# A change to a kernel

A Trainium2 kernel in raw Bass. Each change is traced through the code before it is run; then its result is given, and at the end why.

## The inputs

The reference program's inputs, by name, type and shape:

~~~text
x: float32 [6250, 512]
src: int32 [106250]
dst: int32 [106250]
L0_gnn_W1: float32 [512, 512]
L0_gnn_a_src1: float32 [8, 64]
L0_gnn_a_dst1: float32 [8, 64]
L0_gnn_b1: float32 [512]
L0_gnn_g1: float32 [512]
L0_gnn_beta1: float32 [512]
L0_gnn_W2: float32 [512, 512]
L0_gnn_a_src2: float32 [1, 512]
L0_gnn_a_dst2: float32 [1, 512]
L0_gnn_b2: float32 [512]
L0_gnn_g2: float32 [512]
L0_gnn_beta2: float32 [512]
L0_ffn_gate_w: float32 [8, 512]
L0_ffn_w1: float32 [8, 512, 128]
L0_ffn_b1: float32 [8, 128]
L0_ffn_w2: float32 [8, 128, 512]
L0_ffn_b2: float32 [8, 512]
L0_ffn_sw1: float32 [512, 512]
L0_ffn_sb1: float32 [512]
L0_ffn_sw2: float32 [512, 512]
L0_ffn_sb2: float32 [512]
~~~

## The kernel

This version passes the check below. Parts that the changes do not touch are left out, as marked.

~~~python
from contextlib import ExitStack
import concourse.bass as bass
from concourse import mybir
ALU = mybir.AluOpType
ACT = mybir.ActivationFunctionType
AX = mybir.AxisListType
F32 = mybir.dt.float32
I32 = mybir.dt.int32
BF16 = mybir.dt.bfloat16
P = 128
D = 512
KT = D // P
EPS = 1e-5
SLOPE = 0.2
MAGIC_MINUS = float(0x5F3759DF - (1 << 31) - (1 << 22))
OUTSIDE = 30000.0
class Steps:
    def __init__(self, eng, sem, base=0):
        self.eng, self.sem, self.base, self.n = eng, sem, base, 0
    def link(self, ins):
        self.n += 1
        ins.then_inc(self.sem, 1)
        self.eng.wait_ge(self.sem, self.base + self.n)
def need(eng, sem, n):
    if not isinstance(n, int) or n > 0:
        eng.wait_ge(sem, n)
def gnn_ffn(nc, x, src, dst, W1, a_src1, a_dst1, b1, g1, beta1, W2, a_src2, a_dst2, b2, g2, beta2,
            gate_w, w1, fb1, w2, fb2, sw1, sb1, sw2, sb2, out):
    N = x.shape[0]
    E = src.shape[0]
    H = a_src1.shape[0]
    C = D // H
    NE = gate_w.shape[0]
    NT = -(-N // P)
    LAST = N - (NT - 1) * P
# ... lines 36 to 42 stand in the diff
    FG = 3
    assert NCH < CH and LAST > 0 and C * H == D and NE == 8
    with ExitStack() as ctx:
        def sb(name, shape, dt=F32):
            return ctx.enter_context(nc.sbuf_tensor(name, shape, dt))
        def sem(name):
            return ctx.enter_context(nc.semaphore(name))
        banks = [ctx.enter_context(nc.psum_tensor(f"bank{i}", [P, 512], F32)) for i in range(8)]
        acc_ps, nodes_ps, tr_ps, dense_ps, hid0_ps, hid1_ps, crep_ps, small_ps = banks
        edge_tab = nc.dram_tensor("edge_tab", (CH, 2 * P), F32).ap()
        rel_tab = nc.dram_tensor("rel_tab", (VG * P, P), BF16).ap()
        h_tab = [nc.dram_tensor(f"h_tab{i}", (N, RW), F32).ap() for i in (1, 2)]
        x1_tab = nc.dram_tensor("x1_tab", (N, D), F32).ap()
        acc_tab = nc.dram_tensor("acc_tab", (NT * P, RW), F32).ap()
        ident = sb("ident", [P, P])
        iota_n = sb("iota_n", [P, P])
        iota_p = sb("iota_p", [P, 1])
        ones = sb("ones", [P, P])
        zero_b = sb("zero_b", [P, 512], BF16)
        less = sb("less", [P, NE, NE])
        relN = sb("relN", [P, VG * P])
        srcT = sb("srcT", [P, VG * P], I32)
        quad_tile = sb("quad_tile", [1, QG * P], I32)
        q_end = sb("q_end", [P, NT + 2], I32)
        Wc = [sb("W1s", [P, KT, D]), sb("W2s", [P, KT, D])]
        WA = [sb("WA1", [P, KT, 16]), sb("WA2", [P, KT, 16])]
        vecs = sb("vecs", [P, 6, D])
        sw1_s = sb("sw1_s", [P, KT, D])
        w1_s = sb("w1_s", [P, KT, NE, P])
        sw2_s = sb("sw2_s", [P, KT, D])
        w2_s = sb("w2_s", [P, NE, D])
        gateT = sb("gateT", [P, KT, NE])
        hb = sb("hb", [P, 12])
        b2c = sb("b2c", [NE + 1, D])
        sel = sb("sel", [NE + 1, NE, P])
        AS = sb("AS", [P, NT, 8])
        AD = sb("AD", [P, NT, 8])
        NRb = sb("NRb", [P, NT, 3, 16], BF16)
        ES = sb("ES", [P, NT, 8])
        amax = sb("amax", [P, 8])
        amaxp = sb("amaxp", [P, 8])
        stats = sb("stats", [P, NT, 2])
        sm = sb("sm", [P, 32])
        bn = sb("bn", [P, 6])
        def tile_rows(tab, t, n=P):
            return tab[bass.ds(t * P, n), :] if n == P else tab[(NT - 1) * P:N, :]
        def setup_stage():
            dstage = ctx_stage.enter_context(nc.sbuf_tensor("dstage", [P, CG * P], I32))
            sstage = ctx_stage.enter_context(nc.sbuf_tensor("sstage", [P, CG * P], I32))
            et = ctx_stage.enter_context(nc.sbuf_tensor("et", [P, CG, 2 * P], F32))
            vt = ctx_stage.enter_context(nc.sbuf_tensor("vt", [P, VG, 2 * P], F32))
            cnt = ctx_stage.enter_context(nc.sbuf_tensor("cnt", [P, 64], F32))
            f = [ctx_stage.enter_context(nc.sbuf_tensor(f"f{i}", [P, 64], F32)) for i in range(8)]
            n_i = [ctx_stage.enter_context(nc.sbuf_tensor(f"n{i}", [P, 64], I32)) for i in range(4)]
# ... lines 97 to 112 left out
            s_pads, s_edges, s_const, s_et, s_etout = (sem(n) for n in (
                "edge_pads_set", "edges_loaded", "constants_made", "edge_table_made", "edge_table_stored"))
            s_w, s_dve, s_cnt, s_cntps, s_vidx, s_vg, s_rel, s_relout, s_tr, s_trc, s_wt = (sem(n) for n in (
# ... lines 116 to 118 left out
            s_tile = sem("visit_tiles_known")
            s_ab = sem("attention_vectors_loaded")
# ... lines 121 to 126 left out
            with nc.Block() as block:
                @block.sync
                def _(sp):
# ... lines 130 to 148 left out
                        sp.dma_start(vecs[:, i, :], a.rearrange("(a k) -> a k", a=1).to_broadcast([P, D])).then_inc(s_w, 16)
                    sp.wait_ge(s_w, 16 * (12 + NVEC))
                    sp.wait_ge(s_ab, 16 * 6)
                @block.gpsimd
                def _(pool):
                    nc.gpsimd.memset(ones[:], 1.0).then_inc(s_const, 1)
                    nc.gpsimd.memset(zero_b[:], 0.0).then_inc(s_const, 1)
                    nc.gpsimd.iota(iota_n[:], pattern=[[-1, P]], base=0, channel_multiplier=0, allow_small_or_imprecise_dtypes=True).then_inc(s_const, 1)
                    nc.gpsimd.iota(iota_p[:], pattern=[[0, 1]], base=0, channel_multiplier=1, allow_small_or_imprecise_dtypes=True).then_inc(s_const, 1)
                    nc.gpsimd.iota(vnum[:], pattern=[[P, VG]], base=0, channel_multiplier=1, allow_small_or_imprecise_dtypes=True).then_inc(s_const, 1)
                    pool.wait_ge(s_const, 5)
                    nc.gpsimd.affine_select(out=ident[:], in_=ones[:], compare_op=ALU.is_equal, fill=0.0, base=0, pattern=[[1, P]], channel_multiplier=-1).then_inc(s_const, 1)
                    nc.gpsimd.affine_select(out=sel[:], in_=ones[0:NE + 1, :].rearrange("p (a k) -> p a k", a=1).to_broadcast([NE + 1, NE, P]), compare_op=ALU.is_equal, fill=0.0, base=0, pattern=[[1, NE], [0, P]], channel_multiplier=-1).then_inc(s_const, 1)
                    nc.gpsimd.affine_select(out=less[:], in_=ones[:, 0:NE * NE].rearrange("p (a k) -> p a k", a=NE), compare_op=ALU.is_gt, fill=0.0, base=0, pattern=[[1, NE], [-1, NE]], channel_multiplier=0).then_inc(s_const, 1)
                    pool.wait_ge(s_etout, 16)
                    pool.wait_ge(s_vidx, 1)
                    for k in range(VG):
                        nc.gpsimd.indirect_dma_start(vt[:, k, :], None, edge_tab, bass.IndirectOffsetOnAxis(ap=vt_ci[:, k:k + 1], axis=0)).then_inc(s_vg, 16)
                @block.vector
                def _(dve):
                    st = Steps(dve, s_dve)
                    v = nc.vector
                    v.memset(dstage[:], int(OUTSIDE)).then_inc(s_pads, 1)
                    v.memset(sstage[:], 0).then_inc(s_pads, 1)
                    dve.wait_ge(s_edges, 64)
                    df = et[:, :, 0:P]
                    v.tensor_copy(et[:, :, P:2 * P], sstage[:].rearrange("p (c k) -> p c k", k=P)).then_inc(s_et, 1)
                    st.link(v.tensor_copy(df, dstage[:].rearrange("p (c k) -> p c k", k=P)))
                    dve.sem_inc(s_et, 1)
                    for t in range(1, NT + 1):
                        v.tensor_scalar(junk[:].rearrange("p (c k) -> p c k", k=P), df, float(P * t), 0.0, ALU.is_lt, ALU.add, accum_out=cnt[:, t:t + 1]).then_inc(s_cnt, 1)
                        dve.wait_ge(s_cnt, t)
                    v.memset(cnt[:, 0:1], 0.0).then_inc(s_cnt, 1)
                    dve.wait_ge(s_cntps, 1)
                    first, c0, last_, c1, nvis, nquad, qe, dd = f
                    T1 = NT + 1
                    st.link(v.tensor_copy(first[:, 0:T1], small_ps[:, 0:T1]))
                    st.link(v.tensor_copy(n_i[0][:, 0:T1], first[:, 0:T1]))
                    st.link(v.tensor_scalar(last_[:, 0:NT], first[:, 1:T1], -1.0, None, ALU.add))
                    st.link(v.tensor_copy(n_i[1][:, 0:NT], last_[:, 0:NT]))
                    st.link(v.tensor_single_scalar(n_i[2][:, 0:T1], n_i[0][:, 0:T1], 7, ALU.arith_shift_right))
                    st.link(v.tensor_single_scalar(n_i[3][:, 0:NT], n_i[1][:, 0:NT], 7, ALU.arith_shift_right))
                    st.link(v.tensor_copy(c0[:, 0:T1], n_i[2][:, 0:T1]))
                    st.link(v.tensor_copy(c1[:, 0:NT], n_i[3][:, 0:NT]))
                    st.link(v.tensor_tensor(nvis[:, 0:NT], c1[:, 0:NT], c0[:, 0:NT], ALU.subtract))
                    st.link(v.tensor_scalar(nvis[:, 0:NT], nvis[:, 0:NT], 1.0, 1.0, ALU.add, ALU.max))
                    st.link(v.tensor_scalar(nvis[:, 0:NT], nvis[:, 0:NT], 3.0, None, ALU.add))
                    st.link(v.tensor_copy(n_i[0][:, 0:NT], nvis[:, 0:NT]))
                    st.link(v.tensor_single_scalar(n_i[1][:, 0:NT], n_i[0][:, 0:NT], 2, ALU.arith_shift_right))
                    st.link(v.tensor_copy(nquad[:, 0:NT], n_i[1][:, 0:NT]))
# ... lines 199 to 209 stand in the diff
                    st.link(v.tensor_tensor(big3[:, :, 0:NT - 1], vnum[:, 0:QG].rearrange("p (v a) -> p v a", a=1).to_broadcast([P, QG, NT - 1]),
                                            qe[:, 1:NT].rearrange("p (a t) -> p a t", a=1).to_broadcast([P, QG, NT - 1]), ALU.is_ge))
                    st.link(v.tensor_reduce(qt[:], big3[:, :, 0:NT - 1], AX.X, ALU.add))
                    dve.wait_ge(s_const, 6)
                    for k in range(QG):
                        v.tensor_scalar(qdiag[:, k * P:(k + 1) * P], ident[:], qt[:, k:k + 1], None, ALU.mult).then_inc(s_tile, 1)
                    st.link(v.tensor_scalar(qe[:, 0:T1], qe[:, 0:T1], 4.0, None, ALU.mult))
                    st.link(v.tensor_tensor(dd[:, 0:NT], c0[:, 0:NT], qe[:, 0:NT], ALU.subtract))
                    st.link(v.tensor_tensor(nvis[:, 1:NT], dd[:, 1:NT], dd[:, 0:NT - 1], ALU.subtract))
                    vb = vnum[:].rearrange("p (v a) -> p v a", a=1).to_broadcast([P, VG, NT - 1])
                    qb = qe[:, 1:NT].rearrange("p (a t) -> p a t", a=1).to_broadcast([P, VG, NT - 1])
                    db = nvis[:, 1:NT].rearrange("p (a t) -> p a t", a=1).to_broadcast([P, VG, NT - 1])
                    st.link(v.tensor_tensor(big[:, :, 0:NT - 1], vb, qb, ALU.is_ge))
                    st.link(v.tensor_reduce(vt_t[:], big[:, :, 0:NT - 1], AX.X, ALU.add))
                    st.link(v.tensor_tensor(big2[:, :, 0:NT - 1], big[:, :, 0:NT - 1], db, ALU.mult))
                    st.link(v.tensor_reduce(vt_c[:], big2[:, :, 0:NT - 1], AX.X, ALU.add))
                    st.link(v.tensor_tensor(vt_c[:], vt_c[:], vnum[:], ALU.add))
                    st.link(v.tensor_scalar(vt_c[:], vt_c[:], 0.0, float(NCH), ALU.max, ALU.min))
                    v.tensor_copy(vt_ci[:], vt_c[:]).then_inc(s_vidx, 1)
                    st.link(v.tensor_scalar(vt_o[:], vt_t[:], -float(P), None, ALU.mult))
                    dve.wait_ge(s_tr, 1)
                    st.link(v.tensor_copy(quad_tile[:], hid0_ps[0:1, 0:QG * P]))
                    dve.wait_ge(s_vg, 16 * VG)
                    for k in range(VG):
                        v.tensor_scalar(vt[:, k, 0:P], vt[:, k, 0:P], vt_o[:, k:k + 1], None, ALU.add).then_inc(s_rel, 1)
                    dve.wait_ge(s_rel, VG)
                    v.tensor_copy(relb[:], vt[:, :, 0:P]).then_inc(s_rel, 1)
                    for k in range(VG):
                        dve.wait_ge(s_trc, k + 1)
                        v.tensor_scalar(relN[:, k * P:(k + 1) * P], (tr_ps, dense_ps)[k % 2][:, 0:P], -1.0, None, ALU.mult).then_inc(s_cnt, 1)
                        v.tensor_copy(srcT[:, k * P:(k + 1) * P], (tr_ps, dense_ps)[k % 2][:, P:2 * P]).then_inc(s_cnt, 1)
                    dve.wait_ge(s_ab, 96)
                    for i in range(2):
                        nh = (H, 1)[i]
                        for k in range(KT):
                            for j in range(2):
                                st.link(v.tensor_tensor(prod[:], Wc[i][:, k, :], ab[:, 2 * i + j, :], ALU.mult))
                                st.link(v.tensor_reduce(WA[i][:, k, j * nh:(j + 1) * nh], prod[:].rearrange("p (h c) -> p h c", h=nh), AX.X, ALU.add))
                    dve.wait_ge(s_wt, 1)
                    st.link(v.tensor_copy(gateT[:], acc_ps[:, 0:KT * NE].rearrange("p (k e) -> p k e", k=KT)))
                    st.link(v.tensor_copy(hb[:], nodes_ps[:, 0:12]))
                @block.scalar
                def _(act):
                    act.wait_ge(s_et, 2)
                    act.dma_start(edge_tab.rearrange("(p c) k -> p c k", c=CG), et[:]).then_inc(s_etout, 16)
                    act.wait_ge(s_rel, VG + 1)
                    act.dma_start(rel_tab.rearrange("(k p) e -> p k e", p=P), relb[:]).then_inc(s_relout, 16)
                    act.wait_ge(s_relout, 16)
                @block.tensor
                def _(pe):
# ... lines 260 to 276 left out
        def rsqrt_steps(st, var, o):
            v = nc.vector
            half, y, t1 = (sm[:, o + i:o + i + 1] for i in range(3))
            st.link(v.tensor_scalar(half, var, EPS, 0.5, ALU.add, ALU.mult))
            st.link(v.tensor_scalar(y.bitcast(I32), half.bitcast(I32), -0.5, MAGIC_MINUS, ALU.mult, ALU.add))
            for _ in range(3):
                st.link(v.tensor_scalar(t1, y, y, half, ALU.mult, ALU.mult))
                st.link(v.scalar_tensor_tensor(y, t1, 1.5, y, ALU.subtract, ALU.mult))
            return y
        def bn_row(st, data, o):
            st.link(nc.vector.bn_stats(bn[:], data))
            st.eng.sem_inc(s_stats, 1)
            st.link(nc.vector.bn_aggr(sm[:, o:o + 2], bn[:]))
        def bn_chain(st, o):
            y = rsqrt_steps(st, sm[:, o + 1:o + 2], o + 2)
            st.link(nc.vector.scalar_tensor_tensor(sm[:, o + 5:o + 6], sm[:, o:o + 1], -1.0, y, ALU.mult, ALU.mult))
# ... lines 293 to 297 left out
        def project_stage():
            s_x = [sem("x_loaded_even"), sem("x_loaded_odd")]
            s_st = [sem("h_stored_even"), sem("h_stored_odd")]
            s_v, s_xn, s_tp, s_tc, s_mm, s_ho = (sem(n) for n in (
# ... lines 302 to 308 left out
            with nc.Block() as block:
                @block.sync
                def _(sp):
                    def load(i, k, n=P):
                        sp.dma_start(xin[k][0:n, :], tile_rows(x, 2 * i + k, n)).then_inc(s_x[k], 16)
                    def store(i, k, n=P):
                        sp.wait_ge(s_ho, 2 * i + k + 1)
                        sp.dma_start(tile_rows(h_tab[0], 2 * i + k, n), ho[k][0:n, :]).then_inc(s_st[k], 16)
                    load(0, 0)
                    load(0, 1)
                    with sp.Fori(0, HALF - 1) as i:
# ... lines 320 to 331 left out
                def _(dve):
                    v = nc.vector
                    def body(i, k):
# ... lines 335 to 338 left out
                        st.link(v.tensor_copy(stats[:, bass.ds(t, 1), 0:1], shift))
                        st.link(v.tensor_copy(stats[:, bass.ds(t, 1), 1:2], rstd))
                        assert st.n == KV
                        need(dve, s_tp, t - 1)
                        v.tensor_scalar(xn[k][:], xin[k][:], mean, rstd, ALU.subtract, ALU.mult).then_inc(s_xn, 1)
                    body(0, 0)
                    body(0, 1)
                    with dve.Fori(1, HALF) as i:
# ... lines 347 to 350 left out
                def _(pe):
                    m = nc.tensor
                    def turn(t, k):
                        pe.wait_ge(s_xn, t + 1)
                        need(pe, s_tc, t)
                        for j in range(KT):
                            ins = m.transpose(tr_ps[:, j * P:(j + 1) * P], xn[k][:, j * P:(j + 1) * P], ident[:])
                        ins.then_inc(s_tp, 1)
# ... lines 359 to 367 left out
                    def both(i):
                        turn(2 * i + 1, 1)
                        project(2 * i, 0)
                        turn(2 * i + 2, 0)
                        project(2 * i + 1, 1)
                    turn(0, 0)
                    both(0)
                    with pe.Fori(1, HALF) as i:
# ... lines 376 to 378 left out
                def _(act):
# ... lines 380 to 384 left out
                    def copy_h(i, k):
                        t = 2 * i + k
                        bank, small = (dense_ps, small_ps) if k == 0 else (hid0_ps, hid1_ps)
                        act.wait_ge(s_mm, t + 1)
                        need(act, s_st[k], 16 * i)
                        a.copy(ho[k][:, 0:D], bank[:])
                        a.copy(ho[k][:, D:D + 8], small[:, 0:8])
                        a.copy(AS[:, bass.ds(t, 1), :], small[:, 0:8].rearrange("p (a h) -> p a h", a=1))
                        a.copy(AD[:, bass.ds(t, 1), :], small[:, 8:16].rearrange("p (a h) -> p a h", a=1)).then_inc(s_ho, 1)
                    def both(i):
                        copy_t(2 * i + 1, 1)
                        copy_h(i, 0)
                        copy_t(2 * i + 2, 0)
                        copy_h(i, 1)
                    copy_t(0, 0)
                    both(0)
                    with act.Fori(1, HALF) as i:
                        both(i)
                    copy_h(HALF, 0)
        def reference_stage(c, nh):
            s_r, s_m, s_p, s_z, s_e = (sem(f"{w}{c + 1}") for w in (
                "ref_steps", "partition_max_made", "max_made", "own_logits_made", "own_weights_made"))
            u, r, q, w = (sbs(f"ref{i}_{c}", [P, NT, 8]) for i in range(4))
            with nc.Block() as block:
                @block.vector
                def _(dve):
                    st, v = Steps(dve, s_r), nc.vector
                    v.tensor_reduce(amaxp[:, 0:nh], AS[:, :, 0:nh].rearrange("p t h -> p h t"), AX.X, ALU.max).then_inc(s_m, 1)
                    dve.wait_ge(s_p, 1)
                    mb = amax[:, 0:nh].rearrange("p (a h) -> p a h", a=1).to_broadcast([P, NT, nh])
                    H_ = slice(0, nh)
                    st.link(v.tensor_tensor(u[:, :, H_], AD[:, :, H_], mb, ALU.add))
                    st.link(v.scalar_tensor_tensor(r[:, :, H_], u[:, :, H_], SLOPE, u[:, :, H_], ALU.mult, ALU.max))
                    for o, val in ((0, AD), (nh, r)):
                        st.link(v.tensor_copy(NRb[:, :, 0, o:o + nh], val[:, :, H_]))
                        st.link(v.tensor_tensor(q[:, :, H_], val[:, :, H_], NRb[:, :, 0, o:o + nh], ALU.subtract))
                        st.link(v.tensor_copy(NRb[:, :, 1, o:o + nh], q[:, :, H_]))
                        st.link(v.tensor_tensor(NRb[:, :, 2, o:o + nh], q[:, :, H_], NRb[:, :, 1, o:o + nh], ALU.subtract))
                    st.link(v.tensor_tensor(u[:, :, H_], AS[:, :, H_], AD[:, :, H_], ALU.add))
                    st.link(v.scalar_tensor_tensor(q[:, :, H_], u[:, :, H_], SLOPE, u[:, :, H_], ALU.mult, ALU.max))
                    st.link(v.tensor_tensor(w[:, :, H_], q[:, :, H_], r[:, :, H_], ALU.subtract))
                    v.tensor_scalar(u[:, :, H_], w[:, :, H_], 0.0, None, ALU.min).then_inc(s_z, 1)
                @block.scalar
                def _(act):
                    act.wait_ge(s_z, 1)
                    nc.scalar.activation(ES[:, :, 0:nh], u[:, :, 0:nh], ACT.Exp).then_inc(s_e, 1)
                    act.wait_ge(s_e, 1)
                @block.gpsimd
                def _(pool):
                    pool.wait_ge(s_m, 1)
                    nc.gpsimd.partition_all_reduce(amax[:, 0:nh], amaxp[:, 0:nh], P, bass.bass_isa.ReduceOp.max).then_inc(s_p, 1)
# ... lines 436 to 444 stand in the diff
                 "rows_landed", "rel_landed", "onehotT_made", "node_values_made", "logits_made", "weights_made",
                 "onehot_made", "squares_made", "messages_made", "visits_done", "acc_copied", "indices_copied",
                 "slots_taken", "quad_vector_steps"))
            s_acc = [sem(n("acc_stored_even")), sem(n("acc_stored_odd"))]
            rows = sbs(n("rows"), [P, RING, RW])
            relB = sbs(n("relB"), [P, 2, 4 * P], BF16)
            idx = sbs(n("idx"), [P, RING], I32)
            ST = sbs(n("ST"), [P, 4, P], BF16)
            S = [sbs(n(f"S{k}_"), [P, P]) for k in range(4)]
            sq = sbs(n("sq"), [P, 4, P]) if first else None
            msg = [sbs(n(f"msg{k}_"), [P, D]) for k in range(4)] if first else None
            z1, z2, z3, z4 = (sbs(n(f"z{k}_"), [P, 4, 8]) for k in range(4))
            e_s = sbs(n("e_s"), [P, 2, 4, 8])
            accS = [sbs(n(f"accS{k}_"), [P, RW]) for k in range(2)]
            acc_ps2, den_ps2 = (acc_ps, tr_ps), (small_ps, dense_ps)
            HALF = (NT - 1) // 2
            def bounds(eng, t):
                a = eng.value_load(q_end[0:1, bass.ds(t, 1)], min_val=0, max_val=QMAX)
                b = eng.value_load(q_end[0:1, bass.ds(t + 1, 1)], min_val=1, max_val=QMAX)
                return a, b
            def tiles(eng, tile):
                for t in range(4):
                    tile(t // 2, t % 2)
                with eng.Fori(2, HALF) as i:
                    tile(i, 0)
                    tile(i, 1)
                tile(HALF, 0)
            def heads(ap):
                return ap.rearrange("p (h c) -> p h c", h=nh)
            def spread(ap):
                return ap.rearrange("p (h a) -> p h a", a=1).to_broadcast([P, nh, D // nh])
# ... lines 476 to 516 stand in the diff
                    v = nc.vector
                    KQ = 3
                    def front(u):
                        dve.wait_ge(s_rel, u + 1)
                        need(dve, s_adE, u)
# ... lines 522 to 531 stand in the diff
                        assert st.n == KQ
                        v.tensor_scalar(z4[:, :, 0:nh], z3[:, :, 0:nh], 0.0, None, ALU.min).then_inc(s_z, 1)
                        front(u + 1)
                        dve.wait_ge(s_e, u + 1)
                        for k in range(4):
                            dve.wait_ge(s_main, 4 * u + k + 1 + RING - 4)
                            e_k = e_s[:, bass.ds(u % 2, 1), k, 0:nh].rearrange("p a h -> p (a h)")
                            if first:
                                v.tensor_tensor(heads(msg[k][:]), heads(rows[:, bass.ds(slot + k, 1), 0:D].rearrange("p a n -> p (a n)")),
                                                spread(e_k), ALU.mult).then_inc(s_msg, 1)
                            else:
                                v.tensor_scalar(S[k][:], iota_n[:], relN[:, bass.ds(4 * u + k, 1)], e_k, ALU.is_equal, ALU.mult).then_inc(s_msg, 1)
                    if first:
                        dve.sem_inc(s_msg, RING)
                    front(0)
                    def tile(i, k):
                        a, b = bounds(dve, 2 * i + k)
                        with dve.Fori(a, b) as u:
                            quad(u)
                    tiles(dve, tile)
                @block.scalar
                def _(act):
                    a_ = nc.scalar
                    def squares(u):
                        need(act, s_S, 4 * u)
                        for k in range(4):
                            a_.activation(sq[:, k, :], iota_n[:], ACT.Square, bias=relN[:, bass.ds(4 * u + k, 1)], scale=-1.0).then_inc(s_sq, 1)
                    def quad(u):
                        act.wait_ge(s_z, u + 1)
                        act.wait_ge(s_main, 4 * u - 4 + RING)
                        a_.activation(e_s[:, bass.ds(u % 2, 1), :, 0:nh].rearrange("p a v h -> p (a v) h"), z4[:, :, 0:nh], ACT.Exp).then_inc(s_e, 1)
                        if first:
                            act.wait_ge(s_sq, 4 * u + 4)
                            for k in range(4):
                                act.wait_ge(s_main, 4 * u + k + 1 + RING - 4)
                                a_.activation(S[k][:], sq[:, k, :], ACT.Relu, bias=ones[:, 0:1], scale=-1.0).then_inc(s_S, 1)
                            squares(u + 1)
                    def evacuate(i, k):
                        t = 2 * i + k
                        act.wait_ge(s_main, act_end[k] * 4 + RING)
                        need(act, s_acc[k], 16 * i)
                        a_.copy(accS[k][:, 0:D], acc_ps2[k][:]).then_inc(s_evac, 1)
                        a_.copy(accS[k][:, D:RW], den_ps2[k][:, 0:8]).then_inc(s_evac, 1)
                        act.wait_ge(s_evac, 2 * t + 2)
                        act.dma_start(tile_rows(acc_tab, t), accS[k][:]).then_inc(s_acc[k], 16)
                    act_end = [None, None]
                    def tile(i, k):
                        a, b = bounds(act, 2 * i + k)
                        with act.Fori(a, b) as u:
                            quad(u)
                        act_end[1 - k] = a
                        if k:
                            evacuate(i, 0)
                        elif not (isinstance(i, int) and i == 0):
                            evacuate(i - 1, 1)
                        act_end[k] = b
                    if first:
                        squares(0)
                    tiles(act, tile)
                    evacuate(HALF, 0)
                    act.wait_ge(s_acc[0], 16 * (HALF + 1))
                    act.wait_ge(s_acc[1], 16 * HALF)
                @block.tensor
                def _(pe):
                    m = nc.tensor
                    pe.sem_inc(s_main, RING)
                    def front(u):
                        tq = pe.value_load(quad_tile[0:1, bass.ds(u, 1)], min_val=0, max_val=NT - 1)
                        pe.wait_ge(s_ST, u + 1)
                        for k in range(4):
                            for part in range(3):
                                ins = m.matmul(nodes_ps[:, 16 * k:16 * k + 2 * nh], ST[:, k, :], NRb[:, bass.ds(tq, 1), part, 0:2 * nh].rearrange("p a k -> p (a k)"),
                                               start=(part == 0), stop=(part == 2), skip_group_check=True)
                        ins.then_inc(s_adE, 1)
                    def quad(u, bank, den_bank):
                        front(u + 1)
                        for k in range(4):
# ... lines 609 to 615 stand in the diff
                    front(0)
                    def tile(i, k):
                        a, b = bounds(pe, 2 * i + k)
                        need(pe, s_evac, 2 * (2 * i + k - 1))
                        m.matmul(acc_ps2[k][:], zero_b[:, 0:P], zero_b[:], start=True, stop=False, skip_group_check=True)
                        m.matmul(den_ps2[k][:, 0:16], zero_b[:, 0:P], zero_b[:, 0:16], start=True, stop=False, skip_group_check=True)
                        with pe.Fori(a, b) as u:
                            quad(u, acc_ps2[k], den_ps2[k])
                    tiles(pe, tile)
        def node_stage(c, nh):
            first = c == 0
            bias, gain, shift = (vecs[:, 3 * c + i, :] for i in range(3))
            n = lambda w: f"{w}{c + 1}"
            first_only = ("node_h_made", "node_h_copied")
            second_only = ("residual_summed", "x_normed", "gate_made", "combine_made", "combine_transposed", "combine_copied",
                           "hidden_relu", "weights_spread", "hidden_weighted", "ffn_made", "out_made", "x2_stats_made")
            (s_v, s_nn, s_norm, s_y, s_el, s_mid, s_xl, s_tp, s_tc, s_mm, s_ho, s_g, s_gz, s_ge, s_cw, s_ct,
             s_ctc, s_hid, s_relu, s_crep, s_hs, s_fo, s_out, s_x2n, s_hs0,
             s_own, s_sum, s_pl) = (None if w in (second_only if first else first_only) else sem(n(w)) for w in (
                 "node_vector_steps", "node_stats_made", "normed", "affine_made", "elu_parts_made", "x_new_made",
                 "x_normed", "x_transposed", "node_xT_copied", "node_h_made", "node_h_copied", "gate_made",
                 "gate_shifted", "gate_exp_made", "combine_made", "combine_transposed", "combine_copied",
                 "hidden_made", "hidden_relu", "weights_spread", "hidden_weighted", "ffn_made", "out_made",
                 "x2_stats_made", "xn_or_relu_made", "own_loop_made", "residual_summed", "pool_steps"))
            s_in = [sem(n("node_inputs_even")), sem(n("node_inputs_odd"))]
            s_res = [sem(n("residual_even")), sem(n("residual_odd"))]
            s_sa = [sem(n("node_store_even")), sem(n("node_store_odd"))]
            s_sb = [sem(n("node_h_store_even")), sem(n("node_h_store_odd"))] if first else None
            two = lambda name, w: [sbs(n(f"{name}{k}_"), [P, w]) for k in range(2)]
            ac, ht, xt = two("ac", RW), two("ht", RW), two("xt", D)
            x1t = None if first else two("x1t", D)
            B1, B2 = two("B1", D), two("B2", D)
            NM, Y, RP, EX, XN = two("NM", D), two("Y", D), two("RP", D), two("EX", D), two("XN", D)
            X1 = two("X1", D)
            smn = [sbs(n(f"smn{k}_"), [P, 2]) for k in range(2)]
            sm2 = [sbs(n(f"sm2{k}_"), [P, 2]) for k in range(2)]
            xT = [sbs(n(f"nxT{k}_"), [P, KT, P]) for k in range(2)]
            ho = two("nho", RW) if first else None
            if not first:
                XL = sbs(n("XL"), [P, D])
                hs = sbs(n("hs"), [P, 2, 4, P])
                cw = [sbs(n(f"cw{k}_"), [P, 16]) for k in range(2)]
                ctr = [sbs(n(f"ctr{k}_"), [NE + 1, P]) for k in range(2)]
                c3 = [sbs(n(f"cmp{i}_"), [P, NE, NE]) for i in range(3)]
                g8 = sbs(n("g8"), [P, 8, 8])
                OUT = two("OUT", D)
            small8 = sbs(n("den8"), [P, 2, 8])
            LAGS = 1 if first else 2
            HALF = (NT - 1) // 2
            def steps(eng, step):
                for s in range(4):
                    step(s // 2, s % 2)
                with eng.Fori(2, HALF - 1) as i:
# ... lines 669 to 672 left out
            def at(i, k, back):
                if isinstance(i, int):
# ... lines 675 to 681 left out
            def size(t):
                return LAST if isinstance(t, int) and t == NT - 1 else P
            with nc.Block() as block:
                @block.sync
                def _(sp):
                    def load_sums(t, i, k):
# ... lines 688 to 690 left out
                        sp.dma_start(ht[k][0:r, :], tile_rows(h_tab[c], t, r)).then_inc(s_in[k], 16)
# ... lines 692 to 697 left out
                    def step(i, k):
# ... lines 699 to 701 left out
                        if it := at(i, k, LAGS):
                            t, j, kk = it
                            r = size(t)
                            if first:
# ... lines 706 to 708 left out
                                sp.dma_start(tile_rows(h_tab[1], t, r), ho[kk][0:r, :]).then_inc(s_sb[kk], 16)
# ... lines 710 to 719 left out
                def _(pool):
                    g_ = nc.gpsimd
                    def own_loop(t, j, k):
                        pool.wait_ge(s_in[k], 32 * (j + 1))
                        need(pool, s_nn, t - 1)
                        own = ES[:, bass.ds(t, 1), 0:nh].rearrange("p a h -> p (a h)")
                        g_.tensor_tensor(heads(B1[k][:]), heads(ht[k][:, 0:D]), spread(own), ALU.mult).then_inc(s_own, 1)
                    def affine(t, j, k):
                        pool.wait_ge(s_norm, t + 1)
                        g_.tensor_tensor(NM[k][:], NM[k][:], gain, ALU.mult).then_inc(s_pl, 1)
                        pool.wait_ge(s_pl, t + 1)
                        g_.tensor_tensor(Y[k][:], NM[k][:], shift, ALU.add).then_inc(s_y, 1)
                    def residual(t, j, k):
                        pool.wait_ge(s_res[k], 32 * (j + 1))
                        g_.tensor_tensor(xt[k][:], xt[k][:], x1t[k][:], ALU.add).then_inc(s_sum, 1)
# ... lines 735 to 749 left out
                def _(dve):
                    v = nc.vector
                    def new(st, t, j, k):
                        dve.wait_ge(s_in[k], 32 * (j + 1))
                        own = ES[:, bass.ds(t, 1), 0:nh].rearrange("p a h -> p (a h)")
                        st.link(v.tensor_tensor(small8[:, 0, 0:nh], own, ac[k][:, D:D + nh], ALU.add))
                        st.link(v.reciprocal(small8[:, 1, 0:nh], small8[:, 0, 0:nh]))
                        dve.wait_ge(s_own, t + 1)
                        st.link(v.tensor_tensor(B2[k][:], B1[k][:], ac[k][:, 0:D], ALU.add))
                        if nh == 1:
                            st.link(v.scalar_tensor_tensor(B2[k][:], B2[k][:], small8[:, 1, 0:1], bias, ALU.mult, ALU.add))
                        else:
                            st.link(v.tensor_tensor(heads(B2[k][:]), heads(B2[k][:]), spread(small8[:, 1, 0:nh]), ALU.mult))
                            st.link(v.tensor_tensor(B2[k][:], B2[k][:], bias, ALU.add))
# ... lines 764 to 766 left out
                    def after(st, t, j, k):
                        dve.wait_ge(s_el, t + 1)
                        st.link(v.scalar_tensor_tensor(NM[k][:], EX[k][:], -1.0, RP[k][:], ALU.add, ALU.add))
                        if first:
                            need(dve, s_sa[k], 16 * j)
                            v.tensor_tensor(X1[k][:], NM[k][:], XN[k][:], ALU.add).then_inc(s_mid, 1)
# ... lines 773 to 775 left out
                        v.tensor_tensor(X1[k][:], NM[k][:], xt[k][:], ALU.add).then_inc(s_mid, 1)
# ... lines 777 to 780 left out
                    def gate(st, t, j, k):
# ... lines 782 to 786 left out
                        st.link(v.tensor_reduce(sm[:, 17:18], g8[:, 1, :], AX.X, ALU.add))
                        st.link(v.reciprocal(sm[:, 18:19], sm[:, 17:18]))
                        st.link(v.tensor_scalar(g8[:, 2, :], g8[:, 1, :], sm[:, 18:19], None, ALU.mult))
# ... lines 790 to 793 left out
                        st.link(v.tensor_tensor(c3[2][:], c3[1][:], less[:], ALU.mult))
                        st.link(v.tensor_tensor(c3[1][:], c3[2][:], c3[0][:], ALU.add))
                        st.link(v.tensor_reduce(g8[:, 3, :], c3[1][:], AX.X, ALU.add))
                        st.link(v.tensor_scalar(g8[:, 4, :], g8[:, 3, :], 1.5, None, ALU.is_lt))
                        st.link(v.tensor_tensor(g8[:, 5, :], g8[:, 4, :], g8[:, 2, :], ALU.mult))
                        st.link(v.tensor_reduce(sm[:, 19:20], g8[:, 5, :], AX.X, ALU.add))
                        st.link(v.tensor_scalar(sm[:, 20:21], sm[:, 19:20], 1e-20, None, ALU.add))
# ... lines 801 to 803 left out
                        v.tensor_scalar(cw[k][:, 0:NE], g8[:, 5, :], sm[:, 21:22], None, ALU.mult).then_inc(s_cw, 1)
                    def weigh(t, g):
# ... lines 806 to 808 left out
                        v.tensor_tensor(hv, hv, crep_ps[:], ALU.mult).then_inc(s_hs, 1)
                    def output(t, j, k):
                        dve.wait_ge(s_fo, t + 1)
                        need(dve, s_sa[k], 16 * j)
                        v.tensor_tensor(OUT[k][:], X1[k][:], dense_ps[:], ALU.add).then_inc(s_out, 1)
                    def step(i, k):
                        st = Steps(dve, s_v, (count[0] if isinstance(i, int) else KS * (2 * i + k - 4) + count[1]))
# ... lines 816 to 828 left out
                        if isinstance(i, int):
# ... lines 830 to 838 left out
                def _(act):
                    a_ = nc.scalar
                    def norm(t, j, k):
                        act.wait_ge(s_nn, t + 1)
                        a_.activation(NM[k][:], B2[k][:], ACT.Identity, bias=smn[k][:, 1:2], scale=smn[k][:, 0:1]).then_inc(s_norm, 1)
                        if first:
                            act.wait_ge(s_res[k], 16 * (j + 1))
                            sv = stats[:, bass.ds(t, 1), :].rearrange("p a k -> p (a k)")
# ... lines 847 to 856 left out
                    def copy_h(t, j, k):
# ... lines 858 to 861 left out
                        a_.copy(AS[:, bass.ds(t, 1), 0:1].rearrange("p a h -> p (a h)"), small_ps[:, 0:1])
                        a_.copy(AD[:, bass.ds(t, 1), 0:1].rearrange("p a h -> p (a h)"), small_ps[:, 1:2]).then_inc(s_ho, 1)
# ... lines 864 to 911 left out
                def _(pe):
                    m = nc.tensor
                    def turn(t, k):
                        src_t = X1[k] if first else XL
                        pe.wait_ge(s_mid if first else s_xl, t + 1)
                        need(pe, s_tc, t)
                        for j in range(KT):
                            ins = m.transpose(tr_ps[:, j * P:(j + 1) * P], src_t[:, j * P:(j + 1) * P], ident[:])
                        ins.then_inc(s_tp, 1)
# ... lines 921 to 953 left out
                    def step(i, k):
                        before, mid, late = at(i, k, 0), at(i, k, 1), at(i, k, 2)
                        if first:
                            if mid:
                                turn(mid[0], mid[2])
# ... lines 959 to 973 left out
                        if mid:
                            turn(mid[0], mid[2])
# ... lines 976 to 986 left out
        s_stats, s_ct0, s_hs1, s_h0u = (sem(n) for n in ("row_stats_made", "minus_relu_made", "hidden1_used", "hidden0_used"))
# ... lines 988 to 991 left out
        for stage, *args in stages:
            with ExitStack() as ctx_stage:
                def sbs(name, shape, dt=F32):
                    return ctx_stage.enter_context(nc.sbuf_tensor(name, shape, dt))
# ... lines 996 to 1014 left out
~~~

## The check

Each version is built for the chip and then run in the instruction-level simulator with its race detector on. The run must end, and the outputs must be finite and agree with the reference within bounds. A version can fail by a data race, a semaphore race, a deadlock, NaN or inf, wrong values, a read of memory that it has not written, or a refusal by the build. The simulator fills memory that was never written with NaN and refuses most reads of bytes that still belong to an earlier tile.

## Change 1, to the kernel above

~~~diff
--- before.py
+++ after.py
@@ -36,7 +36,8 @@
     CG = -(-(E + P) // (P * P))
     CH = P * CG
     NCH = -(-E // P)
-    QMAX = (NCH + NT + 3 * NT) // 4 + 1
+    RING = 16
+    QMAX = -(-(NCH + NT + 3 * NT) // RING) * 4
     VG = -(-4 * (QMAX + 2) // P)
     QG = -(-(QMAX + 2) // P)
     RW = D + 8
@@ -199,11 +200,11 @@
                     st.link(v.memset(qe[:], 0.0))
                     st.link(v.memset(last_[:], 0.0))
                     st.link(v.tensor_tensor_scan(qe[:, 1:T1], nquad[:, 0:NT], last_[:, 0:NT], 0.0, ALU.add, ALU.add))
-                    st.link(v.tensor_scalar(first[:, 0:1], qe[:, NT:T1], 1.0, None, ALU.add))
+                    st.link(v.tensor_scalar(first[:, 0:1], qe[:, NT:T1], 3.0, None, ALU.add))
                     st.link(v.tensor_copy(n_i[0][:, 0:1], first[:, 0:1]))
-                    st.link(v.tensor_single_scalar(n_i[1][:, 0:1], n_i[0][:, 0:1], 1, ALU.arith_shift_right))
+                    st.link(v.tensor_single_scalar(n_i[1][:, 0:1], n_i[0][:, 0:1], 2, ALU.arith_shift_right))
                     st.link(v.tensor_copy(first[:, 0:1], n_i[1][:, 0:1]))
-                    st.link(v.tensor_scalar(qe[:, NT:T1], first[:, 0:1], 2.0, None, ALU.mult))
+                    st.link(v.tensor_scalar(qe[:, NT:T1], first[:, 0:1], 4.0, None, ALU.mult))
                     st.link(v.tensor_copy(q_end[:, 0:T1], qe[:, 0:T1]))
                     st.link(v.tensor_copy(q_end[:, T1:T1 + 1], first[:, 0:1]))
                     dve.wait_ge(s_const, 5)
@@ -436,9 +437,7 @@
         def conv_stage(c, nh):
             first = c == 0
             n = lambda w: f"{w}{c + 1}"
-            RING = 8
-            LAG = 3
-            s_row = [sem(n(f"rows_landed_slot{k}_")) for k in range(RING)]
+            s_row = [sem(n(f"rows_of_{w}_quads")) for w in ("even", "odd")]
             s_rb = [sem(n(f"rel_landed_slot{k}_")) for k in range(2)]
             (s_rows, s_rel, s_ST, s_adE, s_z, s_e, s_S, s_sq, s_msg, s_main, s_evac, s_idx, s_taken,
              s_pv) = (sem(n(w)) for w in (
@@ -476,41 +475,41 @@
             with nc.Block() as block:
                 @block.gpsimd
                 def _(pool):
-                    turns = pool.value_load(q_end[0:1, NT + 1:NT + 2], min_val=2, max_val=QMAX // 2)
+                    turns = pool.value_load(q_end[0:1, NT + 1:NT + 2], min_val=2, max_val=QMAX // 4)
                     used = s_msg if first else s_main
+                    def landed(i, q):
+                        pool.wait_ge(s_row[q % 2], 64 * (2 * i + q // 2 + 1))
+                        pool.sem_inc(s_rows, 1)
                     def turn(i):
-                        for k in range(RING):
-                            if k % 4 == 0:
-                                nc.gpsimd.tensor_copy(idx[:, k:k + 4], srcT[:, bass.ds(RING * i + k, 4)]).then_inc(s_idx, 1)
-                                pool.wait_ge(s_idx, 2 * i + k // 4 + 1)
-                            pool.wait_ge(used, RING * i + k + 1)
+                        for q in range(4):
+                            nc.gpsimd.tensor_copy(idx[:, 4 * q:4 * q + 4], srcT[:, bass.ds(RING * i + 4 * q, 4)]).then_inc(s_idx, 1)
+                            pool.wait_ge(s_idx, 4 * i + q + 1)
+                            pool.wait_ge(used, RING * i + 4 * q + 4)
                             pool.sem_inc(s_taken, 1)
-                            nc.gpsimd.indirect_dma_start(
-                                rows[:, k, :], None, h_tab[c],
-                                bass.IndirectOffsetOnAxis(ap=idx[:, k:k + 1], axis=0)).then_inc(s_row[k], 16)
-                            if k >= LAG or not isinstance(i, int):
-                                pool.wait_ge(s_row[(k - LAG) % RING], 16 * i + (16 if k >= LAG else 0))
-                                pool.sem_inc(s_rows, 1)
+                            for k in range(4 * q, 4 * q + 4):
+                                nc.gpsimd.indirect_dma_start(
+                                    rows[:, k, :], None, h_tab[c],
+                                    bass.IndirectOffsetOnAxis(ap=idx[:, k:k + 1], axis=0)).then_inc(s_row[q % 2], 16)
+                            if q or not isinstance(i, int):
+                                landed(i, q - 1)
                     turn(0)
                     with pool.Fori(1, turns) as i:
                         turn(i)
-                    for k in range(RING - LAG, RING):
-                        pool.wait_ge(s_row[k], 16 * turns)
-                        pool.sem_inc(s_rows, 1)
+                    landed(turns, -1)
                 @block.sync
                 def _(sp):
-                    turns = sp.value_load(q_end[0:1, NT + 1:NT + 2], min_val=2, max_val=QMAX // 2)
-                    def turn(i):
+                    pairs = 2 * sp.value_load(q_end[0:1, NT + 1:NT + 2], min_val=2, max_val=QMAX // 4)
+                    def pair(i):
                         for k in range(2):
                             need(sp, s_ST, 2 * i + k - 1)
                             sp.dma_start(relB[:, k, :], rel_tab[bass.ds(8 * i + 4 * k, 4), :].rearrange("(a v) e -> a (v e)", a=1).to_broadcast([P, 4 * P])).then_inc(s_rb[k], 16)
                             if k or not isinstance(i, int):
                                 sp.wait_ge(s_rb[1 - k], 16 * i + (16 if k else 0))
                                 sp.sem_inc(s_rel, 1)
-                    turn(0)
-                    with sp.Fori(1, turns + 1) as i:
-                        turn(i)
-                    sp.wait_ge(s_rb[1], 16 * turns + 16)
+                    pair(0)
+                    with sp.Fori(1, pairs + 1) as i:
+                        pair(i)
+                    sp.wait_ge(s_rb[1], 16 * pairs + 16)
                     sp.sem_inc(s_rel, 1)
                 @block.vector
                 def _(dve):
@@ -522,10 +521,10 @@
                         v.tensor_scalar(ST[:].rearrange("p v e -> p (v e)"), relB[:, bass.ds(u % 2, 1), :].rearrange("p a k -> p (a k)"), iota_p[:], None, ALU.is_equal).then_inc(s_ST, 1)
                     def quad(u):
                         st = Steps(dve, s_pv, KQ * u)
-                        slot = (u % 2) * 4
+                        slot = (u % 4) * 4
                         adE = nodes_ps[:, 0:64].rearrange("p (v k) -> p v k", v=4)
                         dve.wait_ge(s_adE, u + 1)
-                        dve.wait_ge(s_rows, 4 * u + 4)
+                        dve.wait_ge(s_rows, u + 1)
                         st.link(v.tensor_tensor(z1[:, :, 0:nh], rows[:, bass.ds(slot, 4), D:D + nh], adE[:, :, 0:nh], ALU.add))
                         st.link(v.scalar_tensor_tensor(z2[:, :, 0:nh], z1[:, :, 0:nh], SLOPE, z1[:, :, 0:nh], ALU.mult, ALU.max))
                         st.link(v.tensor_tensor(z3[:, :, 0:nh], z2[:, :, 0:nh], adE[:, :, nh:2 * nh], ALU.subtract))
@@ -609,7 +608,7 @@
                             pe.wait_ge(s_msg, 4 * u + k + 1 + (RING if first else 0))
                             if first:
                                 pe.wait_ge(s_S, 4 * u + k + 1)
-                            rhs = msg[k][:] if first else rows[:, bass.ds((u % 2) * 4 + k, 1), 0:D].rearrange("p a n -> p (a n)")
+                            rhs = msg[k][:] if first else rows[:, bass.ds((u % 4) * 4 + k, 1), 0:D].rearrange("p a n -> p (a n)")
                             den = e_s[:, bass.ds(u % 2, 1), k, 0:nh].rearrange("p a h -> p (a h)") if first else ones[:, 0:2]
                             m.matmul(den_bank[:, 0:max(nh, 2)], S[k][:], den, start=False, stop=False, skip_group_check=True)
                             m.matmul(bank[:], S[k][:], rhs, start=False, stop=False, skip_group_check=True).then_inc(s_main, 1)
~~~

### Trace

1. The diff, hunk by hunk.
   - Constants: `RING = 16` moves to the outer function; `QMAX` becomes a multiple of 4.
   - Setup vector steps: the total quad count in `qe[:, NT:T1]` is rounded to 4 instead of 2; `q_end[:, T1]` holds that total over 4.
   - `conv_stage`: local `RING`/`LAG` go, and eight `s_row` semaphores become two, by quad parity.
   - Pool: gathers go in quads of four, with one `used` wait, one `s_taken` and one `s_rows` increment per quad.
   - Sync: `pairs = 2 * turns` replaces `turns`.
   - Vector: slot `(u % 4) * 4`; wait `s_rows, u + 1`.
   - Tensor: rows slot `(u % 4) * 4 + k`.

2. `QMAX`. Let X = NCH + 4·NT. A tile with `nvis` visits takes (nvis + 3) >> 2 quads, and visits sum to at most NCH + NT, so quads m ≤ X // 4. Rounded to 4 this is 4·ceil(m/4), at most 4·ceil(X/16), which is the new `QMAX`. For X = 160, m ≤ 40 and `QMAX` = 40; the old value was 41, yet 40 suffices because 40 is already a multiple of 4. For X = 164, m ≤ 41 rounds to 44, and `QMAX` = 44. The bound holds.

3. Rounding. Total 41: 41 + 3 = 44, shifted by 2 gives 11, times 4 gives 44; `q_end[NT]` = 44 and `q_end[NT+1]` = 11. Every step is linked. The later visit tables use `qe[:, 1:NT]`, so the rounded column enters only the last tile's end. Do the up to three extra quads add edges? Their tile is NT-1, and their chunk runs past NCH-1 and is clamped to NCH, a pad chunk of `OUTSIDE` with sources 0. The one-hot is zero and the gather index is valid.

4. `min_val=2` for turns: `tiles` runs `Fori(2, HALF)` and then `tile(HALF, 0)`, with four tiles before. For the tiles to run once each HALF is at least 3, so NT ≥ 7, and every tile has at least one quad. Seven quads give ceil(7/4) = 2.

5. Semaphore sharing. Question: can a wait on `s_row[q % 2]` be met by a later quad's DMAs? The Trainium skill's DMA page warns that two DMAs in flight on one semaphore can fill each other's count. Turn 0:
   - q=0 issues four gathers on `s_row[0]`, no landed wait.
   - q=1 issues four on `s_row[1]`, then `landed(0, 0)` waits `s_row[0]` ≥ 64·(0+0+1) = 64. All increments issued on it so far total exactly 64.
   - q=2 issues on `s_row[0]` (total 128), then `landed(0, 1)` waits `s_row[1]` ≥ 64, its exact total.
   - q=3 issues on `s_row[1]`, then waits `s_row[0]` ≥ 64·2 = 128, exact.
   Turn 1, q=0 issues on `s_row[0]` (192), then `landed(1, -1)`: -1 % 2 = 1, -1 // 2 = -1, so `s_row[1]` ≥ 64·(2-1+1) = 128, exact. The close `landed(turns, -1)` waits 128·turns, all odd quads. Each wait demands every increment outstanding on that semaphore, and the next same-parity quad is issued only after it. Four DMAs on one semaphore do no harm, since only the full sum is waited for.

6. `s_rows`: one increment after each landed wait, so value u+1 means quads 0..u landed. Total 4·turns increments; vector's last u is 4·turns-1, waiting 4·turns. Counts agree.

7. Slot reuse. Pool at turn i, quad q, waits `used` ≥ 16i + 4q + 4. `used` starts at 16 through `dve.sem_inc(s_msg, RING)` or `pe.sem_inc(s_main, RING)`. At i=0 the waits 4..16 pass once that seed lands. At i=1, q=0: 20 = 16 + 4, so all four visits of quad 0, the previous owner of slots 0–3, are done. In the first layer rows are read by `z1` and the `msg` products, both on vector, with `z1` linked earlier. In the second, the matmul reads rows and increments `s_main`; the vector reads come before `s_msg`, which that matmul waits for. Reader slot for u=4 is (4 % 4)·4 = 0, the same as the writer's. Ordered.

8. `idx` reuse: the copy into `idx[:, 4q:4q+4]` for global quad g overwrites indices of g-4. By then quads through g-2 have been waited as landed, so no gather still reads them. `s_idx` ≥ 4i + q + 1 counts one copy per quad and orders copy before gathers.

9. Deadlock. Pool at quad g blocks on the consumption of g-4 with `s_rows` already at g-1. Vector needs g-3 for quad g-4. No cycle. For the final quad, `landed(turns, -1)` follows the loop without a `used` wait.

10. Other `RING` uses: `4 * u + k + 1 + RING - 4` asks visit k of quad u-1 plus the seed, 16 matching 16; `4 * u - 4 + RING`, `act_end[k] * 4 + RING` and the tensor wait on `s_msg` plus `RING` follow the same seed. `squares` waits on unseeded `s_S`. All stay consistent. `LAG` has no printed remaining reader.

11. Sync. With turns = 11, pairs = 22, i runs 0..22, quads 0..45; `s_rel` reaches 46. Vector's `front` goes to u = 44, needing 45. The last load waits `s_ST` ≥ 2·22+1-1 = 44, and `front` increments 45 times. The end wait 16·22+16 = 368 covers 23 loads on `s_rb[1]`. Greatest `rel_tab` row is 8·22+4+4 = 184 = 4·(44+2), inside `VG * P`. The engine-value multiply has the same form as the old `16 * turns`.

12. Bounds: `srcT` reaches 16·turns = 4·`QMAX`; `rows` ds reaches 12+4 = 16; `quad_tile` is read at 4·turns ≤ `QMAX`, within `QG * P`. Other bytes are written before reads as earlier.

13. Space: `rows` grows by 8·520·4 = 16,640 bytes, `idx` by 32. Fixed tables come to about 87 KB; conv buffers about 54 KB in the first layer. `relN`, `srcT` and per-tile tables depend on N and E; moderate values stay well below the roughly 208 KiB usable. `VG` may rise by one in setup, 1 KiB for `vt` and less for each of the other buffers, whose full list is left out. Semaphore count falls by twelve over two layers.

14. Weighing. No counting fault appears. The riskiest new access is the gather into a quad's four slots under a parity semaphore; `pool.wait_ge(used, RING * i + 4 * q + 4)` and the exact-total wait in `landed` close it. Remaining doubt is unseen setup space and builder limits. The forecast is a pass.

Verdict before the run: it passes the check (chance of passing: 84 in 100).

### Result

The version passed the check.

## Why change 1 passed

A near version deadlocked:

~~~text
DeadlockException: Deadlock detected!
simulate(): machine quiescent with 5 timeline(s) still parked — deadlock:
  Core 0: DVE waits for PL, PL waits for DVE.
  The program has branches, so an instruction said to be still to come may never run.
  Core 0: DVE is stuck at I-10797 (FusedRegOps, just before kernel.py:528): rows_landed1 (Sem141) is 3 and must be >= 4. PL I-1159 (EventSemaphore, just before kernel.py:485) would add 1, but comes 10 instructions after I-1141, where PL is stuck; 4 more instructions would add to it.
[cut]
~~~

From that version to this one:

~~~diff
--- before.py
+++ after.py
@@ -525,5 +525,5 @@
                         adE = nodes_ps[:, 0:64].rearrange("p (v k) -> p v k", v=4)
                         dve.wait_ge(s_adE, u + 1)
-                        dve.wait_ge(s_rows, 4 * u + 4)
+                        dve.wait_ge(s_rows, u + 1)
                         st.link(v.tensor_tensor(z1[:, :, 0:nh], rows[:, bass.ds(slot, 4), D:D + nh], adE[:, :, 0:nh], ALU.add))
                         st.link(v.scalar_tensor_tensor(z2[:, :, 0:nh], z1[:, :, 0:nh], SLOPE, z1[:, :, 0:nh], ALU.mult, ALU.max))
~~~

The change turns `s_rows` from a count of rows into a count of quads. `landed` does one `pool.sem_inc(s_rows, 1)` per quad, and the vector wait was moved to the same unit: `dve.wait_ge(s_rows, u + 1)`. That line is where the kernel could most easily have broken.

The code gives the values. In turn 0 Pool runs `landed` for quads 0, 1 and 2 (at q = 1, 2, 3), so `s_rows` is 3. Turn 1, q = 0 then waits `used` ≥ 20, which is the seed of 16 plus the four messages of quad 0, before it gathers and runs `landed(1, -1)`. Vector needs only 1 for quad 0, makes those messages, and Pool goes on.

The near version differs in that line alone and kept `4 * u + 4`. At u = 0 it needs 4. The message says the same: `rows_landed1` "is 3 and must be >= 4", and the next increment comes after I-1141, where PL is stuck. That I-1141 is the `used` wait on `s_msg` is likely; the printed message does not name its semaphore. Vector waits for Pool's fourth increment, and Pool for vector's first four messages. With `u + 1` the totals also agree: 4·turns increments, last need 4·turns.

On a chip. No chip run of this version is shown, and a pass in the simulator leaves that open.

The trace in hindsight. Steps 6 and 9 decided it. Step 9's "Pool at quad g blocks on the consumption of g-4 with `s_rows` already at g-1" gives 3 at g = 4, the value in the near version's message, against the 1 that vector needs.

Step 11 has a small slip: "Greatest `rel_tab` row is 8·22+4+4 = 184". The slice starts at 180 and takes four rows, so the greatest row is 183 and 184 is its exclusive end; the bound still holds.

Step 13 rested on left-out setup buffers; the pass settles that the space sufficed and the builder accepted the kernel at the sizes run.

To carry over. When a change makes a semaphore count quads instead of rows, recompute every wait on it in the new unit, and compare the first wait with the value the producer has reached when it blocks on that consumer.
